# A change to a kernel

A Trainium2 kernel in Tile. Each change is traced through the code before it is run; then its result is given, and at the end why.

## The inputs

From the reference program:

~~~python
kernel_name = 'mk_conv_preact_d4_conv_nchw128_3db239'
~~~

The reference program's inputs, by name, type and shape:

~~~text
x: float32 [4, 128, 128, 128]
L0_conv_offset_w: float32 [27, 128, 3, 3]
L0_conv_offset_b: float32 [27]
L0_conv_weight: float32 [128, 128, 3, 3]
L1_conv_w3: float32 [16, 128, 5, 7]
L1_conv_w4: float32 [16, 16]
L1_conv_w5: float32 [128, 16]
L2_conv_pre_w: float32 [128]
L2_conv_pre_b: float32 [128]
L2_conv_post_w: float32 [128]
L2_conv_post_b: float32 [128]
L2_conv_dw_w: float32 [64, 1, 3, 3]
L2_conv_in_proj_w: float32 [256, 64]
L2_conv_conv_w: float32 [128, 1, 3, 3]
L2_conv_conv_b: float32 [128]
L2_conv_x_proj_w: float32 [4, 36, 128]
L2_conv_dt_w: float32 [4, 128, 4]
L2_conv_dt_b: float32 [4, 128]
L2_conv_A_logs: float32 [512, 16]
L2_conv_Ds: float32 [512]
L2_conv_out_norm_w: float32 [128]
L2_conv_out_norm_b: float32 [128]
L2_conv_out_proj_w: float32 [64, 128]
L3_conv_W: float32 [128, 128, 3, 3]
L3_conv_b: float32 [128]
~~~

## The kernel

This version passes the check below. Parts that the changes do not touch are left out, as marked.

~~~python
from contextlib import ExitStack
import numpy as np
import concourse.bass as bass
import concourse.tile as tile
from concourse import mybir
from concourse.masks import make_identity
from concourse._compat import with_exitstack
F32 = mybir.dt.float32
I32 = mybir.dt.int32
U32 = mybir.dt.uint32
AF = mybir.ActivationFunctionType
ALU = mybir.AluOpType
PSUM = bass.MemoryType.PSUM
DRAM = bass.MemoryType.DRAM
P = 128
H = 128
W = 128
HW = H * W
R = 4
N = R * W
NBLK = H // R
KK = 9
NST = 16
NDIR = 4
DTR = 4
HALF = P // 2
Q = 32
NG = 4
# ... lines 29 to 35 left out
ROWS = 16
BPS = ROWS // R
SB = 8
# ... lines 39 to 55 left out
def keep_order(tc, started):
    last = {}
    for ins in tc.nc.cur_bb.bb.instructions[started:]:
        before = last.get(ins.engine)
        if before is not None:
            tc.add_manual_dep(
                ins,
                before,
# ... lines 64 to 66 left out
        last[ins.engine] = ins.name
MORE = None
def weave(n, order, ready=lambda t: True):
    total = n + max(step[0] for group in order for step in group if step is not MORE)
    for t in range(total):
        while not ready(t):
            yield None
        left = iter(())
        for k, group in enumerate(order):
            for step in group:
                if step is MORE:
                    next(left, None)
                elif 0 <= t - step[0] < n:
                    more = step[1](t - step[0])
                    left = left if more is None else more
            yield (t + (k + 1) / len(order)) / total
        for _ in left:
            pass
@with_exitstack
def conv_preact_kernel(ctx: ExitStack, tc: tile.TileContext, a: dict, nb: int):
    nc = tc.nc
    x_in, out = a["x"], a["out"]
    const = ctx.enter_context(tc.tile_pool(name="const", bufs=1))
    small = ctx.enter_context(tc.tile_pool(name="small", bufs=2))
    dram = ctx.enter_context(tc.tile_pool(name="dram", bufs=2, space=DRAM))
    pss = ctx.enter_context(tc.tile_pool(name="scps", bufs=1, space=PSUM))
    psb = ctx.enter_context(tc.tile_pool(name="bgps", bufs=1, space=PSUM))
    def load(pool, src, shape, name, **kw):
        t = pool.tile(shape, F32, name=name, **kw)
        nc.sync.dma_start(t, src)
        return t
    def bank(which, name):
        return psb.tile([P, N], F32, name=name, tag=f"bank{which}")
    waiting = []
    beside = {}
    def store(dst, src, after=3, of=None):
        waiting.append([after, of, dst, src])
    def stored(of):
        return all(w[1] is not of for w in waiting)
    def tick():
        for w in waiting:
            w[0] -= 1
        due = [w for w in waiting if w[0] <= 0]
        waiting[:] = [w for w in waiting if w[0] > 0]
        for w in due:
            nc.sync.dma_start(*w[2:])
    def flush():
        while waiting:
            nc.sync.dma_start(*waiting.pop(0)[2:])
    ident = const.tile([P, P], F32, name="ident")
    make_identity(nc, ident)
    less = const.tile([P, P], F32, name="less")
    nc.vector.tensor_scalar_mul(less, ident, -1.0)
    started = len(tc.nc.cur_bb.bb.instructions)
    nc.scalar.preload_act_table_set(LOG_EXP)
# ... lines 122 to 128 stand in the diff
        return vec[:, i : i + 1]
    def eps_col(value, name):
        t = const.tile([P, 1], F32, name=name)
        nc.vector.memset(t, value)
        return t
    gn_eps = eps_col(GN_EPS, "gn_eps")
    pre_eps = eps_col(PRE_EPS, "pre_eps")
    out_eps = eps_col(OUT_EPS, "out_eps")
    minus = eps_col(-1.0, "minus")
    zero = const.tile([P, 2 * P], F32, name="zero")
    nc.vector.memset(zero, 0.0)
    wd = const.tile([P, NDIR, P], F32, name="wd")
    with ExitStack() as s:
        temp = s.enter_context(tc.tile_pool(name="temp", bufs=1))
        xdt = load(temp, a["xdt"], [DTR, NDIR, P], "xdt_sb")
        dtt = load(temp, a["dtt"], [DTR, NDIR, P], "dtt_sb")
        for k in range(NDIR):
            pw = bank(0, "pwd")
            nc.tensor.matmul(pw[:, 0:P], xdt[:, k, :], dtt[:, k, :], start=True, stop=True)
            nc.scalar.copy(wd[:, k, :], pw[:, 0:P])
    neg_a = load(const, a["alog"], [P, NDIR, NST], "neg_a")
    nc.scalar.activation(neg_a, neg_a, AF.Exp)
    nc.vector.tensor_scalar_mul(neg_a, neg_a, -1.0)
    ds = const.tile([P, 1], F32, name="ds")
    nc.vector.reduce_sum(ds, vec[:, V_DS : V_DS + NDIR], axis=mybir.AxisListType.X)
    def blk(t, i):
        return t[:, i * N : (i + 1) * N]
    def rows_of(t, y, n):
        return t[:, y * W : (y + n) * W].rearrange("p (r w) -> p r w", w=W)
    def flat(t):
        return t.rearrange("p r w -> p (r w)")
    def rsqrt(dst, src, eps):
        nc.scalar.activation(dst, src, AF.Ln, bias=eps)
        nc.scalar.activation(dst, dst, AF.Exp, scale=-0.5)
    def gn_affine(stats, which=0):
        both = bank(which, "pmv")
        mv = small.tile([P, 2], F32, name="mv")
        nc.vector.bn_aggr(mv, stats)
        pm = both[:, 0:1]
        nc.tensor.matmul(pm, gmat, mv[:, 0:1], start=True, stop=True)
        d = small.tile([P, 1], F32, name="gnd")
        nc.vector.tensor_sub(d, mv[:, 0:1], pm)
        e = small.tile([P, 1], F32, name="gne")
        nc.vector.scalar_tensor_tensor(e, d, d, mv[:, 1:2], ALU.mult, ALU.add)
# ... lines 173 to 177 left out
        nc.vector.scalar_tensor_tensor(sh, pm, -1.0, sc, ALU.mult, ALU.mult)
# ... lines 179 to 181 left out
    def image(name, parts=P):
        return dram.tile([parts, HW], F32, name=name)
    def layer0_table(st, spare=True):
        xb = x_in[st["b"]].rearrange("c h w -> c (h w)")
# ... lines 186 to 190 left out
        with ExitStack() as s:
            lp = s.enter_context(tc.tile_pool(name="l0l", bufs=2, side="right"))
            got = {}
            def fetch(j):
                got[j] = load(lp, xb[:, 2 * j * N : 2 * (j + 1) * N], [P, 2 * N], "xst", bufs=3)
            def measure(j):
                for i in range(2):
                    nc.vector.bn_stats(stats[:, 2 * j + i, :], blk(got[j], i))
# ... lines 199 to 209 left out
            def fetch_block(i):
                got["x", i] = load(lp, blk(xb, i), [P, N], "xt", bufs=4)
            def normalise(i):
                got["n", i] = xn = lp.tile([P, N], F32, name="xn", bufs=3)
                nc.scalar.activation(xn, got["x", i], AF.Identity, bias=sh, scale=sc)
                store(blk(xnd, i), xn)
            def turn(i):
                got["t", i] = pt = bank(2, "pt") if spare else pss.tile([P, N], F32, name="pt", tag="pa", bufs=2)
                for r in range(R):
                    nc.tensor.transpose(
                        pt[:, r * P : (r + 1) * P], got["n", i][:, r * W : (r + 1) * W], ident
                    )
            def put(i):
                y = i * R
                gt = lp.tile([P, R, P], F32, name="gt", bufs=4)
                nc.scalar.copy(gt, got["t", i])
# ... lines 226 to 235 left out
    def layer0(st):
        while "table" not in st:
            yield None
        xb = x_in[st["b"]].rearrange("c h w -> c (h w)")
        table, xnd = st["table"], st["xn"]
        keep, stats_out = image("x1d"), new_stats(st["b"], 1)
        with ExitStack() as s:
            wp = s.enter_context(tc.tile_pool(name="l0w", bufs=1))
            ow = load(wp, a["ow"], [P, KK, Q], "ow_sb")
            ob = load(wp, a["ob"].partition_broadcast(P), [P, Q], "ob_sb")
# ... lines 246 to 248 left out
            pp = s.enter_context(tc.tile_pool(name="l0p", bufs=2))
# ... lines 250 to 270 left out
            def fetch_strip(j):
                y0 = j * ROWS
                top, end = max(0, y0 - 1), min(H, y0 + ROWS + 1)
                xs = pp.tile([P, ROWS + 2, W], F32, name="xs", bufs=1)
                nc.sync.dma_start(xs[:, 0 : end - top, :], rows_of(xnd, top, end - top))
# ... lines 276 to 278 left out
            def positions(j):
# ... lines 280 to 284 left out
                for t, ty, tx in taps():
                    for q in range(BPS):
                        rs = row_span(y0 + q * R, ty, top)
                        if rs is not None:
                            (ro, rf), (co, cf) = rs, span(tx, W)
                            jobs[q].append((po3[q * Q : (q + 1) * Q, ro, co], ow[:, t, :], xs[:, rf, cf]))
                for n in range(KK):
                    for q in range(BPS):
                        if n < len(jobs[q]):
                            dst, wt, src = jobs[q][n]
                            nc.tensor.matmul(dst, wt, src, start=n == 0, stop=n == len(jobs[q]) - 1)
                    yield
                pos_c = mp.tile([P, N], F32, name="pos_c")
                nc.scalar.copy(pos_c, po)
                yield
                pt = bank(3, "ptp")
                for r in range(R):
                    nc.tensor.transpose(pt[:, r * P : (r + 1) * P], pos_c[:, r * W : (r + 1) * W], ident)
                yield
                off = mp.tile([P, ROWS, Q], F32, name="off")
                nc.vector.tensor_tensor(
                    off,
                    pt.rearrange("p (n c) -> p n c", c=Q),
                    ob.unsqueeze(1).to_broadcast([P, ROWS, Q]),
# ... lines 309 to 311 left out
                nc.scalar.activation(mask, off[:, :, 18:27], AF.Exp, scale=-1.0)
                yield
                got_axis = []
                for axis in range(2):
                    pos = mp.tile([P, ROWS, KK], F32, name=f"pos{axis}")
                    nc.vector.tensor_scalar(
                        pos, off[:, :, axis:18:2], -MAX_OFF, MAX_OFF, ALU.max, ALU.min
                    )
                    base = ybase if axis == 0 else xbase.unsqueeze(1).to_broadcast([P, ROWS, KK])
                    nc.vector.tensor_tensor(pos, pos, base, ALU.add)
                    got_axis.append((yield from floor_weights(pos.rearrange("p r k -> p (r k)"), axis)))
# ... lines 323 to 330 left out
                nc.vector.scalar_tensor_tensor(hy, hy, float(TW), hx, ALU.mult, ALU.add)
# ... lines 332 to 338 left out
            def where(n):
                i, k = divmod(n, KK)
                return i, k, i // BPS, i % BPS
            def gather(n):
                i, k, j, q = where(n)
                if k == 0:
                    got["x", i] = load(pp, blk(xb, i), [P, N], "xres", bufs=2)
                idx = got["i", j][1]
                got["g", n] = g = gp.tile([P, R, 4, P], F32, name="g")
                for r in range(R):
                    m = (r * BPS + q) * KK + k
                    nc.gpsimd.indirect_dma_start(
# ... lines 351 to 353 left out
                        in_offset=bass.IndirectOffsetOnAxis(ap=idx[:, m : m + 1], axis=0),
                    )
            def weigh_low(c):
                def one(n):
# ... lines 358 to 361 left out
                    for r in range(R):
                        nc.scalar.activation(
                            pw[:, r * P : (r + 1) * P] if c == 0 else g[:, r, c, :],
                            g[:, r, c, :], AF.Copy, scale=wv[:, r, q, k, c : c + 1],
                        )
                return one
            def weigh(n):
# ... lines 369 to 373 left out
                for r in range(R):
                    nc.vector.scalar_tensor_tensor(
                        v[:, r, :], g[:, r, 3, :], wv[:, r, q, k, 3:4], pw[:, r, :], ALU.mult, ALU.add
                    )
            def turn(n):
                v, g = got.pop(("v", n)), got.pop(("g", n))
                got["t", n] = pst = bank(1, "pst")
                for r in range(R):
                    dst = pst[:, r * P : (r + 1) * P]
                    nc.tensor.matmul(dst, g[:, r, 2, :], ident, start=True, stop=False)
                    nc.tensor.matmul(dst, v[:, r, :], ident, start=False, stop=True)
            def copy(n):
                got["c", n] = smp = pp.tile([P, N], F32, name="smp")
                nc.scalar.copy(smp, got.pop(("t", n)))
# ... lines 388 to 392 left out
            def add(n):
# ... lines 394 to 399 left out
                store(blk(keep, i), x1)
            per, strips = BPS * KK, H // ROWS
            ahead = {}
            def look(n):
                j, m = divmod(n, per)
# ... lines 405 to 407 left out
                if m > 1:
                    next(ahead.get(j + 1, iter(())), None)
                if m == per - 1:
                    for _ in ahead.get(j + 1, ()):
# ... lines 412 to 417 left out
            for n, _ in enumerate(positions(0)):
                yield share * min(1.0, (n + 1) / 21)
            order = [[(2, weigh_low(1)), (3, turn)], [(5, add), (0, gather), (2, weigh_low(2))],
                     [(2, weigh_low(0))], [(3, copy), (0, look)], [(2, weigh), (4, project)]]
# ... lines 422 to 427 left out
    def layer1(st):
# ... lines 429 to 431 left out
        with ExitStack() as s:
            wp = s.enter_context(tc.tile_pool(name="l1w", bufs=1))
            pp = s.enter_context(tc.tile_pool(name="l1p", bufs=2))
# ... lines 435 to 440 left out
            nc.scalar.copy(w54, pw[0:M, 0:P])
# ... lines 442 to 451 left out
            def fetch(i):
                if i % BPB == 0:
                    top, end = strip(i)
                    got["x", i // BPB] = xr = pp.tile([P, SB + 8, W], F32, name="xr")
                    nc.sync.dma_start(xr[:, 0 : end - top, :], rows_of(x1d, top, end - top))
            def normalise(i):
                j = i // BPB
                top, end = strip(i)
                if i % BPB == 0:
                    got["n", j] = pp.tile([P, SB + 8, W], F32, name="xn1", bufs=3)
                half = (end - top + 1) // 2
                o = slice(0, half) if i % BPB == 0 else slice(half, end - top)
                for y in range(o.start, o.stop, R):
                    sl = slice(y, min(y + R, o.stop))
                    nc.scalar.activation(
                        got["n", j][:, sl, :], got["x", j][:, sl, :], AF.Identity, bias=sh, scale=sc
                    )
            def rows_in(i):
# ... lines 470 to 472 left out
                use = [x for x in use if x[1] is not None]
                for n, (ky, (o, f)) in enumerate(use):
# ... lines 475 to 478 left out
            def copy(i):
                j, q = divmod(i, BPB)
                if q == 0:
                    got["t", j] = pp.tile([M, SB, W], F32, name="t")
                nc.scalar.copy(got["t", j][:, q * R : (q + 1) * R, :], got.pop(("p", i)))
            def move(i):
                j, q = divmod(i, BPB)
# ... lines 486 to 490 left out
            def fetch_block(i):
                got["r", i] = load(pp, blk(x1d, i), [P, N], "xr1", bufs=4)
            def columns_in(i):
                j, q = divmod(i, BPB)
# ... lines 495 to 498 left out
            def add(i):
# ... lines 500 to 502 left out
                store(blk(keep, i), x2)
            order = [[(0, fetch), (5, copy)], [(4, rows_in), MORE], [MORE], [(9, add)], [MORE],
# ... lines 505 to 508 left out
    def layer2_pre(st):
# ... lines 510 to 515 left out
        with ExitStack() as s:
            wp = s.enter_context(tc.tile_pool(name="l2w", bufs=1))
            pp = s.enter_context(tc.tile_pool(name="l2p", bufs=2))
# ... lines 519 to 527 left out
            for t in range(6):
                nc.vector.tensor_mul(convw[:, t, :], convw[:, t, :], inx)
                half = slice(t // 3 * HALF, (t // 3 + 1) * HALF)
                nc.vector.tensor_scalar_mul(diag[:, t % 3, half], eye2, dww[:, t : t + 1])
# ... lines 532 to 536 left out
            pb = bank(0, "pb0")[:, 0:1]
            nc.tensor.matmul(pb, cmat, sh, start=True, stop=True)
            shc = wp.tile([P, 1], F32, name="shc")
            nc.scalar.copy(shc, pb)
            yield 0.0
            got = {}
            def fetch(i):
                got["x", i] = load(pp, blk(x2d, i), [P, N], "xr2", bufs=3)
            def centre(i):
                got["d", i] = pd = bank(2, "pd2")
                nc.tensor.matmul(pd, cms, got.pop(("x", i)), start=True, stop=True)
            def square(i):
                pd = got.pop(("d", i))
                got["d", i] = d = pp.tile([P, N], F32, name="d2", bufs=3)
                nc.scalar.activation(d, pd, AF.Identity, bias=shc)
                got["s", i] = sq = pp.tile([P, N], F32, name="sq2", bufs=3)
                nc.scalar.activation(sq, pd, AF.Square, bias=shc)
# ... lines 554 to 558 left out
            def scale(i):
# ... lines 560 to 571 left out
            def affine(to_block):
                to = {0: slice(1, R + 1), -1: slice(R + 1, R + 2), 1: slice(0, 1)}[to_block]
                of = {0: slice(0, R), -1: slice(0, 1), 1: slice(R - 1, R)}[to_block]
                def one(i):
# ... lines 576 to 578 left out
                    for t, part in zip(window(i + to_block), (slice(HALF, P), low)):
                        nc.scalar.activation(
                            t[part, to, :], d[part, of, :], AF.Identity,
                            bias=vec[part, V_PREB : V_PREB + 1], scale=vec[part, V_PREW : V_PREW + 1],
# ... lines 583 to 588 left out
            def convolve(i):
# ... lines 590 to 597 left out
                for n, (t, ty, tx) in enumerate(use):
# ... lines 599 to 606 left out
            def copy(i):
                j, q = divmod(i, BPB)
                if q == 0:
                    got["us", j] = pp.tile([P, SB, W], F32, name="u2")
                    got["zs", j] = pp.tile([P, SB, W], F32, name="z2")
                sl = slice(q * R, (q + 1) * R)
                nc.scalar.activation(
                    flat(got["us", j][:, sl, :]), got.pop(("u", i)), AF.Identity, bias=col(V_CONVB)
                )
                yt = pp.tile([P, N], F32, name="yt")
                nc.scalar.copy(yt, got.pop(("y", i)))
                store(blk(yd, i)[low], yt[low])
                out = W if i == 0 else 0
                store(yd[HALF:P, i * N - W + out : (i + 1) * N - W], yt[HALF:P, out:])
# ... lines 621 to 623 left out
            def finish_strip(i):
                j, q = divmod(i, BPB)
                z = got["zs", j]
                nc.scalar.copy(flat(z[:, q * R : (q + 1) * R, :]), got.pop(("z", i)))
                if q < BPB - 1:
                    return
                u = got.pop(("us", j))
# ... lines 631 to 633 left out
                if "decays" in beside:
                    beside["decays"]()
# ... lines 636 to 644 left out
                o = y0 % CH
                nc.vector.tensor_copy(got["c"][:, :, o : o + SB].rearrange("p w h -> p h w"), u)
                if (y0 + SB) % CH == 0:
                    c0 = y0 + SB - CH
                    for q in range(4):
                        part = slice(q * W // 4, (q + 1) * W // 4)
                        store(
                            ucol.rearrange("p (w h) -> p w h", h=H)[:, part, c0 : c0 + CH],
                            got["c"][:, part, :], 3 + 3 * q,
                        )
            order = [[(6, convolve), (0, fetch), (2, centre)], [MORE], [MORE], [MORE], [(2, square)],
                     [MORE], [MORE], [(3, spread_variance)], [MORE], [MORE], [(3, invert)], [MORE],
                     [MORE], [(4, affine(-1))], [MORE], [(4, affine(0)), MORE], [(3, scale)], [(5, shift)],
                     [(4, affine(1)), MORE], [(6, copy)], [(6, gate)], [], [(6, finish_strip), MORE], [MORE], [MORE]]
            yield from weave(NBLK, order)
            flush()
        st["out"] = NBLK + 1
    def scan(pull):
        hp = ctx.enter_context(tc.tile_pool(name="sch", bufs=5, side="right"))
        bp = ctx.enter_context(tc.tile_pool(name="scb", bufs=2, side="right"))
        sp = ctx.enter_context(tc.tile_pool(name="scp", bufs=2, side="right"))
        seq = []
        for st in sts:
            for k in (0, 1, 3, 2):
                back = k >= 2
                order = reversed(range(NBLK)) if back else range(NBLK)
                seq += [(st, k, i, back) for i in order]
        carries = {}
        blocks = [{} for _ in seq] + [None]
        ahead = {"turn": -1, "made": 0}
        def decays(at):
            beside["decays"] = lambda: decays(at + 1)
            while ahead["made"] < min(at + 2, len(seq) * NST):
                decay(ahead["made"])
                ahead["made"] += 1
        def fetch(t):
            if t < len(seq):
                st, k, i, _ = seq[t]
                while st.get("out", 0) < (i + 1 if k == 0 else NBLK + 1):
                    pull()
                    tick()
                if "y" not in st:
                    st["y"] = image("yrow"), image("ycol")
# ... lines 688 to 695 stand in the diff
                carries[st["b"], k] = carry = small.tile([P, NST], F32, name="carry")
                nc.vector.memset(carry, 0.0)
            c["carry"] = carries[st["b"], k]
            u = c["u"]
            pdt = pss.tile([P, N], F32, name="pdt", tag="dub")
            nc.tensor.matmul(pdt, wd[:, k, :], u, start=True, stop=True)
            yield
# ... lines 703 to 711 stand in the diff
            one_e = sp.tile([P, N], F32, name="one_e", bufs=1)
            nc.scalar.activation(one_e, e, AF.Identity, bias=1.0)
            yield
            px = pss.tile([P, N], F32, name="pxbc", tag="dub")
            nc.tensor.matmul(px, xbc[:, k, :], u, start=True, stop=True)
            ln = sp.tile([P, N], F32, name="ln", bufs=1)
# ... lines 718 to 790 stand in the diff
        def finish(t):
            st, k, i, back = seq[t]
            y = sp.tile([P, N], F32, name="y", bufs=1)
            nc.scalar.copy(y, blocks[t]["y"])
# ... lines 795 to 812 stand in the diff
            for _ in prepare(t):
                for _ in range(3):
                    pull()
# ... lines 816 to 904 stand in the diff
        CH = 16
        BPC = CH // R
        keep, stats_out = image("x3d"), new_stats(st["b"], 3)
        yrow, ycol = st["y"]
        urow = st["u"][0]
        with ExitStack() as s:
            wp = s.enter_context(tc.tile_pool(name="l2tw", bufs=1))
            lp = s.enter_context(tc.tile_pool(name="l2tl", bufs=3))
            pp = s.enter_context(tc.tile_pool(name="l2tp", bufs=2))
            outt = load(wp, a["outt"], [P, P], "outt_sb")
            event = load(wp, a["event"], [P, P], "event_sb")
            cmd = wp.tile([P, P], F32, name="cmd")
            nc.vector.tensor_scalar_mul(cmd, cmat, ds)
            po = bank(0, "po0")
            nc.tensor.matmul(po[:, 0:P], outt, cmat, start=True, stop=True)
            owc = wp.tile([P, P], F32, name="owc")
            nc.scalar.copy(owc, po[:, 0:P])
            pe = bank(1, "pe0")
            nc.tensor.matmul(pe[:, 0:P], event, cmat, start=True, stop=True)
            evc = wp.tile([P, P], F32, name="evc")
            nc.scalar.copy(evc, pe[:, 0:P])
            got = {}
            def fetch_columns(n):
                y, q = (NBLK - 1 - n) * R // CH * CH, n % BPC
                if q == 0:
                    got["c", y] = lp.tile([P, W, CH], F32, name="ycols", bufs=2)
                part = slice(q * W // BPC, (q + 1) * W // BPC)
                nc.sync.dma_start(
                    got["c", y][:, part, :], ycol.rearrange("p (w h) -> p w h", h=H)[:, part, y : y + CH]
                )
            def fetch(i):
                got["in", i] = (
                    got["c", i * R // CH * CH],
                    load(lp, blk(yrow, i), [P, N], "yrl"),
                    load(lp, blk(urow, i), [P, N], "url"),
                )
            def fetch_gate(i):
                got["z", i] = load(lp, blk(st["z"], i), [P, N], "zl", bufs=5)
                got["y", i] = load(lp, blk(st["y1"], i), [P, N], "yl", bufs=5)
            def fetch_skip(i):
                got["x", i] = load(lp, blk(st["x2"], i), [P, N], "xl", bufs=4)
            def centre(i):
                cols, yr, ur = got.pop(("in", i))
                got["p", i] = pd = bank(0, "pd3")
                nc.tensor.matmul(pd, cmat, yr, start=True, stop=False)
                nc.tensor.matmul(pd, cmd, ur, start=False, stop=False)
                o = i * R % CH
                nc.tensor.matmul(
                    pd.rearrange("p (r w) -> p r w", w=W), cmat,
                    cols[:, :, o : o + R].rearrange("p w h -> p h w"), start=False, stop=True,
                )
            def square(i):
                p = got["p", i]
                got["d", i] = d = pp.tile([P, N], F32, name="d3", bufs=3)
                if engine is nc.gpsimd:
                    nc.scalar.copy(d, p)
# ... lines 961 to 968 left out
            def whiten(i):
                engine.tensor_mul(got["d", i], got.pop(("p", i)), got.pop(("s", i)))
            def colour(i):
                d = got["d", i]
                nc.scalar.activation(d, d, AF.Identity, bias=col(V_ONB), scale=col(V_ONW))
# ... lines 974 to 980 left out
            def square_out(i):
                p = got["q", i]
                got["e", i] = d = pp.tile([P, N], F32, name="d4", bufs=4)
                if engine is nc.gpsimd:
                    nc.scalar.copy(d, p)
# ... lines 986 to 993 left out
            def scale(i):
                engine.tensor_mul(got["e", i], got.pop(("q", i)), got.pop(("t", i)))
            def affine(i):
                d = got["e", i]
                nc.scalar.activation(d, d, AF.Identity, bias=col(V_POSTB), scale=col(V_POSTW))
# ... lines 999 to 1002 left out
            def measure(i):
                d = got.pop(("o", i))
                nc.vector.bn_stats(stats_out[:, i, :], d)
                store(blk(keep, i), d)
            def r(what):
                return lambda n: what(NBLK - 1 - n)
            def ready(n):
                return st["summed"] > min(max(n - 2, -1), NBLK - 1) and stored(st["y"])
            order = [[(2, r(fetch)), (3, r(fetch_gate)), (7, r(fetch_skip))], [(4, r(centre)), (6, r(gated))],
                     [(5, r(spread_variance))], [(9, r(affine))], [(0, fetch_columns), (10, r(measure))],
                     [(4, r(square)), (5, r(invert))], [], [(7, r(spread_out))], [(5, r(whiten)), (9, r(add))],
                     [(6, r(project))], [(7, r(invert_out))], [(5, r(colour))], [(8, r(scale))], [],
                     [(6, r(square_out))], []]
            if engine is nc.vector:
                order = [[(4, r(centre)), (2, r(fetch)), (3, r(fetch_gate)), (4, r(fetch_skip))],
                         [(6, r(scale))], [(0, fetch_columns), (7, r(measure))], [(4, r(square)), (6, r(affine))],
# ... lines 1019 to 1021 left out
            yield from weave(NBLK, order, ready)
            flush()
        st["x3"], st["stats3"] = keep, stats_out
    def layer3(st):
        x3d, stats = st["x3"], st["stats3"]
        ob = out[st["b"]].rearrange("c h w -> c (h w)")
        with ExitStack() as s:
            wp = s.enter_context(tc.tile_pool(name="l3w", bufs=1))
            pp = s.enter_context(tc.tile_pool(name="l3p", bufs=2))
# ... lines 1031 to 1041 left out
            def fetch(i):
                if i % BPB == 0:
                    top, end = strip(i)
                    got["x", i // BPB] = xr = pp.tile([P, SB + 2, W], F32, name="xr3", bufs=4)
                    nc.sync.dma_start(xr[:, 0 : end - top, :], rows_of(x3d, top, end - top))
            def normalise(i):
                j = i // BPB
                top, end = strip(i)
                if i % BPB == 0:
                    got["n", j] = pp.tile([P, SB + 2, W], F32, name="xn3", bufs=3)
                half = (end - top + 1) // 2
                o = slice(0, half) if i % BPB == 0 else slice(half, end - top)
                nc.scalar.activation(
                    got["n", j][:, o, :], got["x", j][:, o, :], AF.Identity, bias=sh, scale=sc
                )
            def convolve(i):
# ... lines 1058 to 1061 left out
                for t, ty, tx in taps():
                    rs = row_span(y, ty, top)
                    if rs is not None:
                        (ro, rf), (co, cf) = rs, span(tx, W)
                        jobs.append((p[:, ro, co], w[:, t, :], xn[:, rf, cf]))
                at = slice(y - top, y - top + R)
                for x in (0, W - 1):
                    jobs.append((p[:, :, x : x + 1], edge, xn[:, at, x : x + 1]))
# ... lines 1070 to 1072 left out
                for n, (dst, wt, src) in enumerate(jobs):
                    nc.tensor.matmul(dst, wt, src, start=n == 0, stop=n == len(jobs) - 1)
                    yield
            def add(i):
                y, top = i * R, strip(i)[0]
                o = pp.tile([P, N], F32, name="o")
                at = slice(y - top, y - top + R)
                nc.vector.scalar_tensor_tensor(
                    o, flat(got.pop(("p", i))), col(V_B3), flat(got["x", i // BPB][:, at, :]), ALU.add, ALU.add
                )
                store(blk(ob, i), o)
# ... lines 1084 to 1087 left out
    def chain(parts):
        total = sum(w for _, w in parts)
        done = 0.0
        for stage, w in parts:
            for f in stage:
                yield None if f is None else (done + w * f) / total
            done += w
    def abreast(one, other):
        at, then = 0.0, 0.0
        for at in one:
            yield 0.5 * (at + then)
            while then < min(1.0, 1.05 * at):
                then = next(other, 1.0)
                yield 0.5 * (at + then)
# ... lines 1102 to 1112 left out
    def together(main, side, share):
        at = 0.0
        def pull():
            nonlocal at
            f = next(side, 1.0)
            at = at if f is None else f
            return f is not None
        for f in main(pull):
            while at < f * share and pull():
# ... lines 1122 to 1125 left out
    last = nb - 1
    def loads(engine, stage, spare=False):
        for f in stage:
            beside["busy"], beside["spare"] = engine, spare
            yield f
        beside["busy"], beside["spare"] = None, False
    def head(b):
        st = sts[b]
        table = [(loads(None, layer0_table(st), True), 12)] if b < 2 else []
        return table + [(loads("POOL", layer0(st)), 28), (loads("PE", layer1(st), True), 14),
                (loads("PE", layer2_pre(st), True), 36)]
    def tail(b):
        load = "PE" if b + 1 < last else None
        engine = nc.vector if load else nc.gpsimd
        post, conv = loads(load, layer2_post(sts[b], engine), True), layer3(sts[b])
        if b + 2 > last:
# ... lines 1142 to 1150 left out
    drain(chain(first[2:-1]))
    begun = rest(first[-1][0], lambda: sts[0].get("out", 0) >= 4)
    def around(b):
        side = [(begun, 18)] if b == 0 else tail(b - 1)
        if b < last:
            return side + head(b + 1)
        load, rounds = sum(w for _, w in side), NBLK + 10
        side = [(stage, (NDIR * NBLK + LATE - rounds) * w / load) for stage, w in side]
        return side + [(loads(None, layer2_post(sts[b]), True), rounds)]
    over = 1 + LATE / (NDIR * NBLK)
    side = chain([(chain(around(b)), over if b == last else 1) for b in range(nb)])
    together(scan, side, nb / (nb - 1 + over))
    drain(layer3(sts[last]))
    keep_order(tc, started)
def layouts(i):
    def c(v):
        return np.ascontiguousarray(v)
    def taps_first(w):
        o, ci, kh, kw = w.shape
        return c(w.transpose(1, 2, 3, 0).reshape(ci, kh * kw, o))
    def rows(v, top, shape):
        z = np.zeros(shape, v.dtype)
        z[top : top + v.shape[0]] = v
        return z
    f = np.float32
    ka = np.arange(KK)
    eye = np.eye(P, dtype=f)
    x = {"x": c(i["x"])}
    ow = np.zeros((P, KK, Q), f)
    ow[:, :, 0:27] = taps_first(i["L0_conv_offset_w"])
    x["ow"] = ow
    x["ob"] = rows(i["L0_conv_offset_b"], 0, (Q,))
    x["w0"] = taps_first(i["L0_conv_weight"])
    x["w3"] = c(i["L1_conv_w3"].transpose(1, 2, 3, 0).reshape(P, 5, 7 * 16))
    x["w4"] = c(np.tile(i["L1_conv_w4"], (1, 7)))
    x["w5"] = c(i["L1_conv_w5"].T)
    x["inx"] = c(np.tile(i["L2_conv_in_proj_w"][:P].T, (2, 1)))
    x["inz"] = rows(i["L2_conv_in_proj_w"][P:].T, HALF, (P, P))
    cw, dw = i["L2_conv_conv_w"].reshape(P, KK).T, i["L2_conv_dw_w"].reshape(HALF, KK)
    x["convw"] = c(np.stack([rows(cw[0:3], 0, (6, P)), cw[3:9]]))
    x["dww"] = c(np.concatenate([dw[:, 3:9], rows(dw[:, 0:3].T, 0, (6, HALF)).T], axis=0))
    xp = i["L2_conv_x_proj_w"]
    x["xdt"] = c(xp[:, :DTR].transpose(1, 0, 2))
# ... lines 1194 to 1199 stand in the diff
    ow[:, 1::2] = i["L2_conv_out_proj_w"].T
    x["outt"] = c(ow.T)
    x["w_l3"] = taps_first(i["L3_conv_W"])
    v = [i[n] for n in ("L2_conv_pre_w", "L2_conv_pre_b", "L2_conv_post_w", "L2_conv_post_b", "L2_conv_conv_b",
                        "L2_conv_out_norm_w", "L2_conv_out_norm_b", "L3_conv_b")]
    x["vec"] = c(np.stack(v + list(i["L2_conv_dt_b"]) + list(i["L2_conv_Ds"].reshape(NDIR, P)), axis=1))
# ... lines 1206 to 1214 stand in the diff
    x["ybase"] = c(x["ybase"].reshape(H // ROWS, BPS, R, KK).transpose(0, 2, 1, 3).reshape(H, KK))
    x["xbase"] = (np.arange(W)[:, None] - 1 + ka % 3).astype(f)
    return x
def kernel(**inputs):
    import concourse.bacc as _bacc
    import concourse.tile as _tile
    from concourse import mybir as _mybir
    from concourse.bass_utils import run_bass_kernel_spmd as _run
    arrays = layouts({k: np.asarray(v) for k, v in inputs.items()})
    nc = _bacc.Bacc("TRN2", target_bir_lowering=False, num_devices=1)
    args, feed = {}, {}
    for name, v in arrays.items():
        feed[f"in_{name}_dram"] = v
        args[name] = nc.dram_tensor(f"in_{name}_dram", v.shape, _mybir.dt.from_np(v.dtype), kind="ExternalInput").ap()
    args["out"] = nc.dram_tensor("out_0_dram", arrays["x"].shape, F32, kind="ExternalOutput").ap()
    with _tile.TileContext(nc) as tc:
        conv_preact_kernel(tc, args, arrays["x"].shape[0])
    r = _run(nc, [feed], core_ids=[0])
    return r.results[0]["out_0_dram"]
~~~

## The check

Each version is built for the chip and then run in the instruction-level simulator with its race detector on. The run must end, and the outputs must be finite and agree with the reference within bounds. A version can fail by a data race, a semaphore race, a deadlock, NaN or inf, wrong values, a read of memory that it has not written, or a refusal by the build. The simulator fills memory that was never written with NaN and refuses most reads of bytes that still belong to an earlier tile. Tile gives a tile its slot at its first write; tiles of one tag take their slots in the order in which the code first writes them, while other ready work may be reordered; a deadlock over slots is found when the kernel is built.

## Change 1, to the kernel above

~~~diff
--- before.py
+++ after.py
@@ -122,7 +122,8 @@
     gmat = load(const, a["gmat"], [P, P], "gmat_sb")
     jmat = load(const, a["jmat"], [P, P], "jmat_sb")
     cmat = load(const, a["cmat"], [P, P], "cmat_sb")
-    gather = load(const, a["gather"], [P, NG, P], "gather_sb")
+    gather = load(const, a["gather"], [P, Q], "gather_sb")
+    xb = load(const, a["xb"], [P, NDIR, NG, P], "xb_sb")
     xbc = load(const, a["xbc"], [P, NDIR, P], "xbc_sb")
     vec = load(const, a["vec"], [P, NVEC], "vec_sb")
     def col(i):
@@ -688,8 +689,8 @@
                 us = st["u"]
                 if not stored(us[0]):
                     flush()
-                blocks[t]["u"] = load(sp, blk(us[k % 2], i), [P, N], "u", bufs=2)
-        def prepare(t, on_pe=False):
+                blocks[t]["u"] = load(sp, blk(us[k % 2], i), [P, N], "u", bufs=4)
+        def prepare(t):
             st, k, i, back = seq[t]
             c = blocks[t]
             if (st["b"], k) not in carries:
@@ -703,9 +704,8 @@
             dtb = col(V_DTB + k)
             e = sp.tile([P, N], F32, name="e", bufs=1)
             nc.scalar.activation(e, pdt, AF.Abs, bias=dtb)
-            steps = sp.tile([P, 2, N], F32, name="steps")
-            delta, du = steps[:, 0, :], steps[:, 1, :]
-            nc.scalar.activation(delta, pdt, AF.Relu, bias=dtb)
+            above = sp.tile([P, N], F32, name="above", bufs=1)
+            nc.scalar.activation(above, pdt, AF.Relu, bias=dtb)
             yield
             nc.scalar.activation(e, e, AF.Exp, scale=-1.0)
             yield
@@ -718,73 +718,74 @@
             nc.scalar.activation(ln, one_e, AF.Ln)
             yield
             nc.scalar.activation(one_e, one_e, AF.Identity, bias=minus)
-            bc = sp.tile([2 * NST, N], F32, name="bc")
+            bc = sp.tile([2 * NST, N], F32, name="bc", bufs=1)
             nc.scalar.copy(bc, px[0 : 2 * NST])
             c["bc"] = bcd = dram.tile([2, NST, N], F32, name="bcd", bufs=4)
             store(bcd.rearrange("j s t -> (j s) t"), bc)
             yield
-            if on_pe:
-                yield
-                yield
-                pd = pss.tile([P, N], F32, name="psum", tag="dub")
-                for n, (t, sign) in enumerate(((e, ident), (one_e, less), (ln, ident), (delta, ident))):
-                    nc.tensor.matmul(pd, sign, t, start=n == 0, stop=n == 3)
-                yield
-                nc.scalar.copy(delta, pd)
-                yield
-            else:
-                nc.gpsimd.tensor_sub(e, e, one_e)
-                yield
-                nc.gpsimd.tensor_add(ln, ln, e)
-                yield
-                nc.gpsimd.tensor_add(delta, delta, ln)
-                yield
+            yield
+            yield
+            pd = pss.tile([P, N], F32, name="psum", tag="dub")
+            for n, (t, sign) in enumerate(((e, ident), (one_e, less), (ln, ident), (above, ident))):
+                nc.tensor.matmul(pd, sign, t, start=n == 0, stop=n == 3)
+            yield
+            steps = sp.tile([P, 2, N], F32, name="steps", bufs=1)
+            delta, du = steps[:, 0, :], steps[:, 1, :]
+            nc.scalar.copy(delta, pd)
+            yield
             nc.gpsimd.tensor_mul(du, delta, u)
             c["steps"] = sd = dram.tile([P, 2 * N], F32, name="stepsd", bufs=4)
             store(sd, steps.rearrange("p j t -> p (j t)"))
         def spread_steps(t, g):
-            blocks[t]["p", g] = p = sp.tile([P, 2, N], F32, name="spread", bufs=3)
-            src = blocks[t]["steps"][g * Q : (g + 1) * Q]
-            nc.sync.dma_start(
-                p.rearrange("p j t -> p (j t)"), src.unsqueeze(1).to_broadcast([Q, P // Q, 2 * N])
-            )
-        def inputs_up(t, g):
-            blocks[t]["pdu", g] = p = pss.tile([P, N], F32, name="dub", tag="dub")
-            nc.scalar.copy(p, blocks[t]["p", g][:, 1, :])
-        def last_input(t, g):
+            blocks[t]["d", g] = p = sp.tile([P, N], F32, name="delta", bufs=6)
+            src = blocks[t]["steps"][g * Q : (g + 1) * Q, 0:N]
+            nc.sync.dma_start(p, src.unsqueeze(1).to_broadcast([Q, P // Q, N]))
+        def spread_products(t):
+            blocks[t]["du"] = p = sp.tile([P, NG, N], F32, name="du", bufs=1)
+            for g in range(NG):
+                src = blocks[t]["steps"][g * Q : (g + 1) * Q, N : 2 * N]
+                nc.sync.dma_start(p[:, g, :], src.unsqueeze(1).to_broadcast([Q, P // Q, N]))
+        def states_up(t, j):
             c = blocks[t]
-            c["h", g] = h = hp.tile([P, NG, N], F32, name="h")
-            nc.gpsimd.tensor_mul(h[:, NG - 1, :], c["p", g][:, 1, :], c["bb"][:, NG - 1, :])
-        def spread_states(t, what):
-            blocks[t][what] = p = bp.tile([P, NG, N], F32, name=what)
-            src = blocks[t]["bc"][("bb", "cb").index(what)].rearrange("(s n) t -> s (n t)", n=NG)
+            c["pb", j] = p = pss.tile([P, N], F32, name="dub", tag="dub")
+            nc.tensor.matmul(p, xb[:, seq[t][1], j, :], c["u"], start=True, stop=True)
+        def inputs(t, j, engine):
+            c = blocks[t]
+            c["h", j] = h = hp.tile([P, NG, N], F32, name="h")
+            b = c["pb", j] if engine is nc.vector else c["bb"]
+            engine.tensor_mul(h, c["du"], b.unsqueeze(1).to_broadcast([P, NG, N]))
+        def spread_inputs(t):
+            blocks[t]["bb"] = p = bp.tile([P, N], F32, name="bb", bufs=1)
+            src = blocks[t]["bc"][0].rearrange("(s n) t -> s n t", n=NG)[:, NG - 1, :]
+            nc.sync.dma_start(p, src.unsqueeze(0).to_broadcast([Q, P // Q, N]))
+        def spread_outputs(t):
+            blocks[t]["cb"] = p = bp.tile([P, NG, N], F32, name="cb")
+            src = blocks[t]["bc"][1].rearrange("(s n) t -> s (n t)", n=NG)
             nc.sync.dma_start(
                 p.rearrange("p n t -> p (n t)"), src.unsqueeze(0).to_broadcast([Q, P // Q, NG * N])
             )
         def decay(n):
             t, n = divmod(n, NST)
-            g, ng = divmod(n, NG)
+            j, g = divmod(n, NG)
             k = seq[t][1]
             turn = (ahead["turn"] + 1) % 3
             if turn == 2 and not beside.get("spare"):
                 turn = 0
             ahead["turn"] = turn
             pa = bank(3, "pa3") if turn == 2 else pss.tile([P, N], F32, name="pa", bufs=2)
-            nc.scalar.activation(pa, blocks[t]["p", g][:, 0, :], AF.Exp, scale=neg_a[:, k, n : n + 1])
+            at = g * NG + j
+            nc.scalar.activation(pa, blocks[t]["d", g], AF.Exp, scale=neg_a[:, k, at : at + 1])
             blocks[t]["a", n] = pa
-        def sums(t, g, half):
+        def sums(t, j):
             c = blocks[t]
             second = seq[t][3]
-            if g == 0 and half == 0:
+            if j == 0:
                 c["y"] = pss.tile([P, N], F32, name="yacc")
-            last = g == NG - 1 and half == 1
-            parts = (2 * half, 2 * half + 1)
-            if half and c.get(("added", g)):
-                parts = parts[:1]
-            for ng in parts:
+            last = j == NG - 1
+            for g in range(NG):
                 nc.tensor.matmul(
-                    c["y"], gather[:, g, :], c["h", g][:, ng, :],
-                    start=g == 0 and ng == 0, stop=last and ng == parts[-1] and not second,
+                    c["y"][g * Q : (g + 1) * Q, :], gather, c["h", j][:, g, :],
+                    start=j == 0, stop=last and not second,
                 )
             if last and second:
                 nc.tensor.matmul(c["y"], ident, c["before"], start=False, stop=True)
@@ -795,18 +796,14 @@
             store(blk(st["y"][k % 2], i), y, of=st["y"])
             blocks[t] = None
             st["summed"] = t % (NDIR * NBLK) + 1 - 3 * NBLK
-        def carry_on(t, g, half):
+        def carry_on(t, j):
             end = 0 if seq[t][3] else N - 1
-            n = g * NG + 2 * half
-            h = blocks[t]["h", g][:, 2 * half : 2 * half + 2, :]
-            nc.scalar.copy(blocks[t]["carry"][:, n : n + 2].unsqueeze(2), h[:, :, end : end + 1])
-        def outputs(t, g, half, engine=nc.gpsimd):
+            h = blocks[t]["h", j]
+            nc.scalar.copy(blocks[t]["carry"][:, j * NG : (j + 1) * NG].unsqueeze(2), h[:, :, end : end + 1])
+        def outputs(t, j, engine=nc.gpsimd):
             c = blocks[t]
-            h = c["h", g][:, 2 * half : 2 * half + 2, :]
-            engine.tensor_mul(h, h, c["cb"][:, 2 * half : 2 * half + 2, :])
-            if half and g % 2 and beside.get("busy") == "PE":
-                engine.tensor_add(h[:, 0, :], h[:, 0, :], h[:, 1, :])
-                c["added", g] = True
+            h = c["h", j]
+            engine.tensor_mul(h, h, c["cb"][:, j, :].unsqueeze(1).to_broadcast([P, NG, N]))
         for t in range(2):
             fetch(t)
         for t in range(2):
@@ -816,89 +813,79 @@
                     tick()
             fetch(t + 2)
         flush()
-        for what in ("bb", "cb"):
-            spread_states(0, what)
-        for g in range(2):
+        spread_inputs(0)
+        spread_outputs(0)
+        for g in range(NG):
             spread_steps(0, g)
-        inputs_up(0, 0)
+        spread_products(0)
+        states_up(0, 0)
         decays(-1)
         slots = len(seq) * NST
         for t, (st, k, i, back) in enumerate(seq):
             c = blocks[t]
             carry = c["carry"]
-            on_pe = beside.get("busy") == "POOL"
-            more = prepare(t + 2, on_pe) if t + 2 < len(seq) else iter(())
+            more = prepare(t + 2) if t + 2 < len(seq) else iter(())
             if t > 0:
                 fetch(t + 3)
-            for g in range(NG):
-                then = (t, g + 1) if g + 1 < NG else (t + 1, 0)
-                soon = (t, g + 2) if g + 2 < NG else (t + 1, g + 2 - NG)
-                before = (t, g - 1) if g else (t - 1, NG - 1)
-                earlier = (t, g - 2) if g > 1 else (t - 1, g + NG - 2)
-                ready = ("h", g) in c
-                if not ready:
-                    c["h", g] = hp.tile([P, NG, N], F32, name="h")
-                h, n = c["h", g], NG - 1 if ready else NG
-                nc.vector.tensor_tensor(
-                    h[:, 0:n, :], c["pdu", g].unsqueeze(1).to_broadcast([P, n, N]), c["bb"][:, 0:n, :], ALU.mult
-                )
-                on_vector = beside.get("busy") == "POOL"
+            on_vector = beside.get("busy") == "POOL"
+            c["by"] = nc.vector if on_vector else nc.gpsimd
+            for j in range(NG):
+                then = (t, j + 1) if j + 1 < NG else (t + 1, 0)
+                before = (t, j - 1) if j else (t - 1, NG - 1)
+                earlier = (t, j - 2) if j > 1 else (t - 1, j + NG - 2)
+                if ("h", j) not in c:
+                    inputs(t, j, nc.vector)
+                h = c["h", j]
                 if before[0] >= 0:
-                    carry_on(*before, 1)
-                if soon[0] < len(seq):
-                    spread_steps(*soon)
-                at = t * NST + g * NG
+                    carry_on(*before)
+                if t + 1 < len(seq) and j < 2:
+                    spread_steps(t + 1, j)
+                at = t * NST + j * NG
                 decays(at)
-                if g == 1:
-                    if t + 1 < len(seq):
-                        spread_states(t + 1, "bb")
-                if g == 2 and t + 1 < len(seq):
-                    spread_states(t + 1, "cb")
-                if g == 3 and back:
+                if j == 1 and t + 1 < len(seq):
+                    spread_inputs(t + 1)
+                if j == 2 and t + 1 < len(seq):
+                    spread_outputs(t + 1)
+                if j == 3 and back:
                     c["before"] = load(sp, blk(st["y"][k % 2], i), [P, N], "before", bufs=1)
-                for ng in range(NG):
-                    n = g * NG + ng
-                    if ng == 1:
+                for g in range(NG):
+                    n = j * NG + g
+                    if g == 1:
                         decays(at + 1)
-                        if before[0] >= 0 and not on_vector:
-                            outputs(*before, 1)
-                        if g > 1 and then[0] < len(seq) and not on_pe:
-                            inputs_up(*then)
+                        if t + 1 < len(seq) and j == 3:
+                            spread_steps(t + 1, 2)
+                            spread_steps(t + 1, 3)
+                        if t + 1 < len(seq) and j == (2 if c["by"] is nc.gpsimd else 3):
+                            spread_products(t + 1)
+                        if before[0] >= 0:
+                            outputs(*before, c["by"] if j % 2 else nc.gpsimd)
                         if earlier[0] >= 0:
-                            sums(*earlier, 1)
-                    if ng == 2 and g == 1 and t > 0:
+                            sums(*earlier)
+                    if g == 2 and j == 1 and t > 0:
                         finish(t - 1)
-                    if n % NST and ng != 2:
+                    if n and g != 2:
                         next(more, None)
-                    if ng == 2 and before[0] >= 0 and on_vector:
-                        outputs(*before, 1, nc.vector)
-                    if ng == 2:
-                        carry_on(t, g, 0)
+                    if g == 2:
                         decays(at + 2)
-                        if g % 2 and not on_vector and then[0] < len(seq):
-                            last_input(*then)
+                        if j == 0 and c["by"] is nc.gpsimd:
+                            inputs(t, NG - 1, nc.gpsimd)
                         next(more, None)
-                        if (g < 2 or on_pe) and then[0] < len(seq):
-                            inputs_up(*then)
-                    if ng == 3:
-                        outputs(t, g, 0, nc.vector if on_vector and g == NG - 1 else nc.gpsimd)
-                        if before[0] >= 0:
-                            sums(*before, 0)
-                    o, f = h[:, ng, :], c["a", n]
+                        if then[0] < len(seq) and not (then[1] == NG - 1 and c["by"] is nc.gpsimd):
+                            states_up(*then)
+                    o, f = h[:, g, :], c["a", n]
                     if back:
                         o, f = o[:, ::-1], f[:, ::-1]
                     nc.vector.tensor_tensor_scan(o, f, o, carry[:, n : n + 1], ALU.mult, ALU.add)
-                    if ng == 3:
+                    if g == 3:
                         decays(at + 3)
                     yield (t * NST + n + 1) / slots
             for _ in more:
                 pass
         t = len(seq) - 1
-        carry_on(t, NG - 1, 1)
-        outputs(t, NG - 1, 1)
-        sums(t, 2, 1)
-        sums(t, 3, 0)
-        sums(t, 3, 1)
+        carry_on(t, NG - 1)
+        outputs(t, NG - 1)
+        sums(t, 2)
+        sums(t, 3)
         finish(t)
         flush()
     def layer2_post(st, engine=nc.gpsimd):
@@ -1194,6 +1181,8 @@
     x["dtt"] = c(i["L2_conv_dt_w"].transpose(2, 0, 1))
     x["xbc"] = np.zeros((P, NDIR, P), f)
     x["xbc"][:, :, 0 : 2 * NST] = xp[:, DTR:].transpose(2, 0, 1)
+    bs = xp[:, DTR : DTR + NST].reshape(NDIR, P // Q, NG, P).transpose(3, 0, 2, 1)
+    x["xb"] = c(np.tile(bs, (1, 1, 1, Q)))
     al = i["L2_conv_A_logs"].reshape(NDIR, NG, Q, P // Q, NG)
     x["alog"] = c(al.transpose(2, 3, 0, 1, 4).reshape(P, NDIR, NST))
     ow = np.zeros((P, P), f)
@@ -1206,9 +1195,7 @@
     x["gmat"] = np.kron(np.eye(P // 4, dtype=f), np.full((4, 4), 0.25, f))
     x["jmat"] = np.full((P, P), 1.0 / P, f)
     x["cmat"] = eye - x["jmat"]
-    x["gather"] = np.zeros((P, NG, P), f)
-    for g in range(NG):
-        x["gather"][:, g, g * Q : (g + 1) * Q] = np.repeat(np.eye(Q, dtype=f), P // Q, axis=0)
+    x["gather"] = c(np.repeat(np.eye(Q, dtype=f), P // Q, axis=0))
     x["event"] = c(np.tile((np.repeat(np.eye(HALF, dtype=f), 2, axis=1) * (np.arange(P) % 2 == 0).astype(f)).T, (1, 2)))
     x["eye2"] = np.tile(np.eye(HALF, dtype=f), (2, 1))
     x["ybase"] = (np.arange(H)[:, None] - 1 + ka // 3).astype(f)
~~~

### Trace

1. Hunks in order.
- Constants: `gather` shrinks from [P, NG, P] to [P, Q]. `xb` [P, NDIR, NG, P] is new.
- `fetch`: tag `u` goes from 2 to 4 buffers.
- `prepare`: one path only. `above` is new. `steps` and `bc` drop to 1 buffer, and `steps` is allocated late.
- Helpers: `delta` x6 and `du` x1 replace `spread`. `states_up` writes tag `dub` from PE. `bb` becomes [P, N] x1. `decay`, `sums`, `carry_on` and `outputs` now index a tile by state j and hold groups g inside it.
- Prologue, main loop and tail are rewritten.
- `layouts`: `xb` added, `gather` reshaped.

2. Does the new state layout agree with the data? Partition p = 4q+s holds channel 32g+q and state 4s+j. `bs` is reshaped (NDIR, 4, NG, P) and transposed to (P, NDIR, j, s), then tiled Q times, so column m has s = m%4. `states_up` therefore gives B of state 4s+j on partition m. `neg_a` is stored at g*NG+n with n the inner state, and `decay` reads `at = g * NG + j` while storing under slot j*NG+g. The scan reads `c["a", n]` with n = j*NG+g and `h[:, g, :]`. `cb[:, j, :]` is state 4s+j. These agree.

3. `spread_inputs` takes `[:, NG - 1, :]` of "(s n) t", which is state 4s+3. It is used only for `inputs(t, NG - 1, nc.gpsimd)`, so j = 3 matches. GpSimd reads `du` and `bb`, both in SBUF. VectorE reads `du` in SBUF and `pb` in PSUM, a single PSUM tensor input. The Trainium skill's PSUM page allows one such input and bars GpSimd from PSUM, and both rules are kept.

4. Sums: `gather` row p has its one at column p//4, so output g*Q+q adds the four s lanes. Output starts are 0, 32, 64, 96 with M = 32. `start=j == 0` is issued once in each quadrant. Could the second quadrant's start wipe the first's bits? The skill's PSUM page says the cleared region is the bank times the written quadrants, so each quadrant is independent. All use K = 128, one row tile. For backward tiles the closing `ident` matmul without start finds every bit set in all four quadrants and adds. The layer0 `po3` matmuls already use the same 32-column form.

5. Tag `dub` has one slot, so the order matters. `next(more)` runs at n = 1..15, call number n.
- n=1 pdt; n=2 reads it (Abs, Relu), then `states_up(t,1)`.
- n=3 Exp; the top of j=1 reads pb1; n=4 one_e.
- n=5 px; n=6 copies it to `bc`, then `states_up(t,2)`.
- n=7 empty; the top of j=2 reads pb2; n=8 empty.
- n=9 pd; n=10 copies it to `delta`, then `states_up(t,3)` in vector mode.
- n=11 is the du product; the top of j=3 reads pb3; n=14 `states_up(t+1,0)`.
Every reader precedes the next writer. In GpSimd mode pb3 is skipped, and `("h", 3) in c` avoids its read. PSUM stays at pa 2, dub 1, yacc 1, banks 4, which is 8.

6. Tag `u`: the prologue loads u0..u3. Tile 1 fetches u4, needing u0's slot. The last reader of u0 is `states_up(0, ...)` by n=10 of tile 0. At tile t the live set is t..t+3, exactly 4, so it fits.

7. Tag `delta`, 6 slots: at the top of j=0 there are d(t,0..3) plus d(t+1,0), and at j=1 also d(t+1,1), six in all. At j=3, g=1, `decays(at + 1)` with at=12 issues slot 14 before the two spreads, so d(t,0), d(t,1) and d(t,2) have had all their readers. Two slots are needed and three are free. d(t,3) is last read at g=2 (slot 15), before tile t+1 asks for another. The first use of d(t+1,2) is slot 18, well after n=13. No cycle.

8. `du`, one slot: in GpSimd mode the readers are the tops of j=0,1,2 and the GpSimd product at j=0, g=2; the reload is at j=2, g=1. In vector mode the top of j=3 is last and the reload is at j=3, g=1. `c["by"]` is fixed for the tile, so a change of `busy` midway cannot mix the modes. `bb`: reader at j=0, g=2, reload at j=1. In vector mode it is only written, which is harmless. `cb`: the last use of cb(t) is at t+1, j=0, g=1; cb(t+2) is loaded at t+1, j=2, so two are live.

9. `h`, 5 slots, first writes in GpSimd mode h0, h3, h1, h2. At the top of j=1 in tile t+1 the live ones are h(t,3), h(t+1,0), h(t+1,3) and the new one, four. `sums(t,3)` comes at j=1, g=1 and frees one before j=2. Mode changes only delay h3. No shortage.

10. Carry: `carry_on(*before)` at the top reads h(j-1) before `outputs(*before)` at g=1 overwrites it. Columns j*NG..j*NG+3 match `carry[:, n : n + 1]`. For j=3 the carry is written at the top of the next tile and read at its j=3. `finish(t - 1)` at j=1, g=2 follows `sums(t-1,3)` at g=1, and no later line uses that block. The new `yacc` starts at j=2, g=1, after the copy. The tail does carry, outputs, then sums 2 and 3; sums 1 ran at j=3, so nothing is dropped.

11. Are `steps` in DRAM written before the earlier `spread_steps(t+1, 0)` at the top of tile t? They were made in tile t-1 at n=11 with `store` delay 3, and five yields follow (n=11..15). The lines that call `tick` once per yield are left out, so this rests on that rate. For tile 0 the printed `flush()` closes it. One-buffer `steps` is rewritten at n=10 of the next tile, long after that store; `bc` likewise from n=6 to n=6. `above` is written at n=2 and read at n=9.

12. Space in bytes per partition: xb +8192, gather -1920, u +4096, steps -4096, above +2048, bc -2048, spread to delta 0, du +8192, bb -14336. The net is +128 with the scan pools open. The full total cannot be formed, and the growth is small. Before the scan opens, const alone has grown by 6272, with the scan pools absent.

13. Names: `xb` inside `layer0` and `layer0_table` is local there, and `gather(n)` is local to `layer0`; `scan` sees the constants. The removed `on_pe`, `soon` and `inputs_up` have no printed user left. DMA sources [Q, 4, N] into [P, N] have the same form as the former spread.

14. Weighing: no certain fault was found. The riskiest access is the early `spread_steps(t + 1, j)` read, closed by the `store(sd, ...)` queued at n=11 of the previous tile plus its three ticks. Next are the six `delta` slots, closed by `decays(at + 1)` ahead of the two spreads. The residual risk is the unseen tick rate and 128 bytes of SBUF. The version is expected to pass.

Verdict before the run: it passes the check (chance of passing: 82 in 100).

### Result

The version passed the check. It also gave the right result on a Trainium2 chip.

## Why change 1 passed

A near version deadlocked:

~~~text
DeadlockException: Deadlock detected!
Tile delta_22304 (needed by I-22305, InstDMACopy from kernel.py::742) is waiting for a slot of tag 'delta' (without tag= or offset=, a tile's tag is its name) of pool 'scp' (bufs=6); all of that tag's slots are held by delta_22034, delta_22078, delta_22130, delta_22177, delta_22218, delta_22260.
If the tiles on a line above must be live at the same time, raise bufs= for their tag or give some of them another tag.
  line 1214, in kernel: with _tile.TileContext(nc) as tc:
~~~

From that version to this one:

~~~diff
--- before.py
+++ after.py
@@ -839,5 +839,5 @@
                 if before[0] >= 0:
                     carry_on(*before)
-                if t + 1 < len(seq):
+                if t + 1 < len(seq) and j < 2:
                     spread_steps(t + 1, j)
                 at = t * NST + j * NG
@@ -853,4 +853,7 @@
                     if g == 1:
                         decays(at + 1)
+                        if t + 1 < len(seq) and j == 3:
+                            spread_steps(t + 1, 2)
+                            spread_steps(t + 1, 3)
                         if t + 1 < len(seq) and j == (2 if c["by"] is nc.gpsimd else 3):
                             spread_products(t + 1)
~~~

The tightest place is tag `delta`: `bufs=6`, four tiles per block. At the top of j=1 in tile t the six slots hold the four tiles of t and two of t+1.

Each tile of t has one reader per j: `decay` reads `blocks[t]["d", g]` in slots g, 4+g, 8+g and 12+g. None is free before slot 12.

This version stops the early loads with `j < 2` and issues the last two at j=3, g=1, after `decays(at + 1)`. With at=12 that call has written slots up to 14, so the readers of groups 0, 1 and 2 all stand before the new writes. Two slots are wanted and three come free.

The near version called `spread_steps(t + 1, j)` at every j. At the top of j=2 it asks for a seventh tile, while `decays(7)` has by itself reached only slot 8. The message shows this: `delta_22304` waits and six `delta` tiles hold every slot.

A wait alone is not a cycle. Likely the blocked load holds up later loads on the sync queue, side work on the scalar engine waits for those, and the releasing `decay` stands behind that work, since `keep_order` ties each engine to code order. The message names the tag and holders, not this chain. The slot count comes from code and message.

The trace in hindsight. The forecast was right. Step 7 decided it: six live at j=1, and "Two slots are needed and three are free" after slot 14. The recount agrees, as do the 128-byte net in step 12 and the eight banks in step 5. Step 7 took the main loop's `decays` calls alone; `beside["decays"]()` in `finish_strip` can run slots ahead, and the pass settles that it never needs an unloaded tile here. Step 11 rested on left-out lines for the tick rate; the pass settles that for the simulator, and the correct chip result agrees. Step 12 left the SBUF total open; the build settles it.

To carry over. When a prefetch for the next block shares a tag with tiles that are read until late in the current block, count the live tiles at each new first write and check that the last readers of enough old tiles stand before it in the code.
